# A change to a kernel

A Trainium2 kernel in Tile for eight cores. Each change is traced through the code before it is run; then its result is given, and at the end why.

## The inputs

From the reference program:

~~~python
kernel_name = 'mk_macaron_d2_jaxref_r8_421d48'
~~~

The reference program's inputs, by name, type and shape, before any split over the cores:

~~~text
L0_attn_hidden_states: bfloat16 [4, 512, 256]
L0_attn_q_w: bfloat16 [256, 256]
L0_attn_q_b: bfloat16 [256]
L0_attn_k_w: bfloat16 [256, 256]
L0_attn_k_b: bfloat16 [256]
L0_attn_v_w: bfloat16 [256, 256]
L0_attn_v_b: bfloat16 [256]
L0_attn_o_w: bfloat16 [256, 256]
L0_attn_o_b: bfloat16 [256]
L0_ffn_router_w: bfloat16 [32, 256]
L0_ffn_gate_w: bfloat16 [32, 96, 256]
L0_ffn_up_w: bfloat16 [32, 96, 256]
L0_ffn_down_w: bfloat16 [32, 256, 96]
L1_attn_D_param: bfloat16 [256]
L1_attn_log_dt: bfloat16 [256]
L1_attn_A_real_log: bfloat16 [256, 8]
L1_attn_A_imag: bfloat16 [256, 8]
L1_attn_C_re: bfloat16 [256, 8]
L1_attn_C_im: bfloat16 [256, 8]
L1_ffn_gate_w: bfloat16 [8, 256]
L1_ffn_shared_wg: bfloat16 [352, 256]
L1_ffn_shared_wu: bfloat16 [352, 256]
L1_ffn_shared_wd: bfloat16 [256, 352]
L1_ffn_exp_wg: bfloat16 [8, 176, 256]
L1_ffn_exp_wu: bfloat16 [8, 176, 256]
L1_ffn_exp_wd: bfloat16 [8, 256, 176]
~~~

## The kernel

This version passes the check below.

~~~python
import numpy as np
import ml_dtypes
from concourse import mybir
from concourse.masks import make_identity
AX = ("core_a", "core_b", "hbm")
BF = mybir.dt.bfloat16
HF = mybir.dt.float16
F32 = mybir.dt.float32
ACT = mybir.ActivationFunctionType
OP = mybir.AluOpType
GROUPS = [list(range(8))]
def input_shard_spec():
    return {
        "L0_attn_hidden_states": (None, AX, None),
        "L0_attn_q_w": (AX, None),
        "L0_attn_k_w": (AX, None),
        "L0_attn_v_w": (AX, None),
        "L0_attn_o_w": (AX, None),
        "L0_ffn_gate_w": (AX, None, None),
        "L0_ffn_up_w": (AX, None, None),
        "L0_ffn_down_w": (AX, None, None),
        "L1_ffn_shared_wg": (AX, None),
        "L1_ffn_shared_wu": (AX, None),
        "L1_ffn_shared_wd": (None, AX),
        "L1_ffn_exp_wg": (AX, None, None),
        "L1_ffn_exp_wu": (AX, None, None),
        "L1_ffn_exp_wd": (AX, None, None),
    }
def kernel(tc, ins, outs):
    from contextlib import ExitStack
    with ExitStack() as es:
        build(tc, ins, outs, es)
class Op:
    def __init__(self, eng, cost, fn, lat, table, takes, bias):
        self.eng, self.cost, self.fn, self.lat = eng, cost, fn, lat
        self.table, self.takes, self.bias = table, takes, bias
        self.deps, self.users = [], []
        self.path = 0.0
        self.locks = None
        self.delay = 0.0
        self.end = None
class Slots:
    def __init__(self, n):
        self.free = [0.0] * n
class Plan:
    LAT = {"PE": 0.2, "ACT": 0.19, "DVE": 0.13, "POOL": 0.1, "DQ": 0.35, "SP": 0.0, "IN": 0.0}
    def __init__(self):
        self.ops = []
        self.writers, self.readers = {}, {}
        self.slot_users = {}
        self.bias = 0.0
    def op(self, eng, cost, fn=None, r=(), w=(), table=None, takes=None, after=(), lat=None, bias=None):
        o = Op(eng, cost, fn, self.LAT[eng] if lat is None else lat, table, takes, self.bias if bias is None else bias)
        deps = set(after)
        for k in r:
            deps.update(self.writers.get(k, ()))
        for k in w:
            deps.update(self.writers.get(k, ()))
            deps.update(self.readers.get(k, ()))
        for k in r:
            self.readers.setdefault(k, []).append(o)
        for k in w:
            self.writers[k] = [o]
            self.readers[k] = []
        for k in (*r, *w):
            if k in self.slot_users:
                self.slot_users[k].append(o)
        if takes is not None:
            self.slot_users[takes[1]] = [o]
        o.deps = list(deps)
        for d in deps:
            d.users.append(o)
        self.ops.append(o)
        return o
    def schedule(self):
        for o in reversed(self.ops):
            o.path = o.cost + max((u.path + o.lat for u in o.users), default=0.0)
        for o in self.ops:
            o.prio = o.path + o.bias
        left = {o: len(o.deps) for o in self.ops}
        avail = [o for o in self.ops if not o.deps]
        free = {}
        table, lock = None, None
        held = {k: list(v) for k, v in self.slot_users.items()}
        holder = {}
        order = []
        while avail:
            best = None
            per = {}
            for o in avail:
                t = 0.0
                for d in o.deps:
                    t = max(t, d.end + (d.lat if d.eng != o.eng or o.eng not in ("PE", "DQ") else 0.0))
                t += o.delay
                if o.takes is not None:
                    f = min(o.takes[0].free)
                    if f == float("inf"):
                        continue
                    t = max(t, f)
                if lock is not None and o.table == "silu":
                    continue
                ready = t
                if o.table is not None and o.table != table:
                    ready = t - 1.283
                st = max(free.get(o.eng, 0.0), ready)
                per.setdefault(o.eng, []).append((st, t, o))
            for e, c in per.items():
                t0 = min(x[0] for x in c)
                win = 0.12 if e != "PE" else 0.06
                st, t, o = max((x for x in c if x[0] <= t0 + (0.3 if x[2].prio > 2000 else win)), key=lambda x: x[2].prio)
                while True:
                    fits = [x for x in c if x[0] < st - 1e-6 and x[0] + x[2].cost <= st + 0.02 and (x[2].table is None or x[2].table == table)]
                    if not fits:
                        break
                    st, t, o = max(fits, key=lambda x: x[2].prio)
                if best is None or st < best[0]:
                    best = (st, t, o)
            assert best is not None, "the plan holds every slot"
            st, t, o = best
            avail.remove(o)
            if o.table is not None:
                if o.table != table:
                    st += 1.283
                    table = o.table
                st = max(st, t)
            if o.locks is not None:
                lock = o.locks or None
            o.start = st
            o.end = st + o.cost
            free[o.eng] = o.end
            if o.takes is not None:
                slots, key = o.takes
                i = slots.free.index(min(slots.free))
                slots.free[i] = float("inf")
                holder[key] = (slots, i)
            for key in list(holder):
                h = held[key]
                if o in h:
                    h.remove(o)
                    if not h:
                        slots, i = holder.pop(key)
                        slots.free[i] = max(u.end + u.lat for u in self.slot_users[key])
            order.append(o)
            for u in o.users:
                left[u] -= 1
                if not left[u]:
                    avail.append(u)
        assert len(order) == len(self.ops)
        order.sort(key=lambda o: o.start)
        return order
class Buf:
    def __init__(self, make):
        self.make, self.tile = (make, None) if callable(make) else (None, make)
    def __getitem__(self, i):
        if self.tile is None:
            self.tile = self.make()
        return self.tile[i]
def build(tc, ins, outs, es):
    nc = tc.nc
    V, S, P, T, SY = nc.vector, nc.scalar, nc.gpsimd, nc.tensor, nc.sync
    es.enter_context(tc.manual_schedule())
    const = es.enter_context(tc.sbuf_pool(name="const", bufs=1))
    work = es.enter_context(tc.sbuf_pool(name="work", bufs=6))
    pg_pool = es.enter_context(tc.psum_pool(name="pg", bufs=2))
    pu_pool = es.enter_context(tc.psum_pool(name="pu", bufs=2))
    px_pool = es.enter_context(tc.psum_pool(name="px", bufs=1))
    pm_pool = es.enter_context(tc.psum_pool(name="pm", bufs=2))
    slots = {"pg": Slots(2), "pu": Slots(2), "pm": Slots(2), "sg": Slots(8), "h1": Slots(8), "h": Slots(12)}
    pools = {"pg": pg_pool, "pu": pu_pool, "pm": pm_pool, "sg": work, "h1": work, "h": work}
    plan = Plan()
    plan.bias = 5000.0
    op = plan.op
    uid = [0]
    def st(shape, dt, name=None):
        uid[0] += 1
        return Buf(const.tile(list(shape), dt, name=f"{name or 't'}_{uid[0]}"))
    def rot(kind, shape, dt):
        b = Buf(lambda: pools[kind].tile(list(shape), dt, name=kind, **({"bufs": len(slots[kind].free)} if pools[kind] is work else {})))
        return b, (slots[kind], b)
    gn = st([128, 3, 256], BF, "gn")
    un = st([128, 3, 256], BF, "un")
    xin = st([128, 2, 256], BF, "xin")
    dn = st([128, 2, 4, 96], BF, "dn")
    rn = st([40, 256], BF, "rn")
    sel = st([128, 8, 128], HF, "sel")
    an = st([128, 256], BF, "an")
    bias = st([128, 4, 256], BF, "bias")
    gn1 = st([128, 2, 2, 256], BF, "gn1")
    dn1 = st([128, 2, 220], BF, "dn1")
    cst = st([128, 38], BF, "cst")
    sv = st([128, 2, 2], BF, "sv")
    sm = st([128, 4, 2, 8], BF, "sm")
    sel_np = (np.arange(32)[:, None] == (np.arange(1024) // 32)[None, :]).astype(np.float16)
    sel_d = nc.inline_tensor(sel_np, name="sel")
    cst_np = np.zeros((128, 38), np.float32)
    pp = np.arange(128)
    cst_np[:, 0:32] = (pp[:, None] % 32 // 16 == np.arange(32)[None, :] // 16)
    cst_np[:, 32:34] = (pp[:, None] % 32 // 16 == np.arange(2)[None, :])
    cst_np[:, 34:38] = (pp[:, None] // 32 == np.arange(4)[None, :])
    cst_d = nc.inline_tensor(cst_np.astype(ml_dtypes.bfloat16), name="cst")
    gsr = ins["L0_ffn_gate_w"][:, :, :].flatten_outer_dims().rearrange("(p c) h -> p c h", p=128)
    usr = ins["L0_ffn_up_w"][:, :, :].flatten_outer_dims().rearrange("(p c) h -> p c h", p=128)
    SY.dma_start(out=xin[:], in_=ins["L0_attn_hidden_states"][:, :, :].flatten_outer_dims().rearrange("(s p) h -> p s h", s=2))
    S.dma_start(out=gn[:, 0], in_=gsr[:, 0])
    SY.dma_start(out=un[:, 0], in_=usr[:, 0])
    S.dma_start(out=gn[:, 1:3], in_=gsr[:, 1:3])
    SY.dma_start(out=un[:, 1:3], in_=usr[:, 1:3])
    SY.dma_start(out=rn[0:32, :], in_=ins["L0_ffn_router_w"][:, :])
    SY.dma_start(out=rn[32:40, :], in_=ins["L1_ffn_gate_w"][:, :])
    idb_t = st([128, 128], BF, "idb")
    make_identity(nc, idb_t[:])
    idb = idb_t[:]
    idh = st([128, 128], HF, "idh")
    V.tensor_copy(out=idh[:], in_=idb)
    warm = st([128, 1], F32, "warm")
    V.memset(warm[:], 0.0)
    S.activation(out=warm[:], in_=warm[:], func=ACT.Silu)
    V.memset(sel[:].rearrange("p r c -> p (r c)"), 0.0)
    SY.dma_start(out=sel[0:32].rearrange("p r c -> p (r c)"), in_=sel_d[:, :])
    negh = st([128, 1], F32, "negh")
    P.memset(negh[:], -0.5)
    idc = st([128, 128], BF, "idc")
    V.tensor_scalar(out=idc[:], in0=idb, scalar1=1.0 / 64, scalar2=None, op0=OP.mult)
    wpad = []
    for s in range(2):
        wq = st([128, 128], HF, "wpad")
        P.memset(wq[:], 0.0)
        wpad.append(wq)
    onesrow = st([128, 128], BF, "onesrow")
    P.memset(onesrow[:], 0.0)
    P.memset(onesrow[0:33, :], 1.0)
    minus1 = st([128, 1], F32, "minus1")
    smallrow = st([128, 128], BF, "smallrow")
    P.memset(smallrow[:], 0.0)
    P.memset(smallrow[0:1, :], 1.0 / 64)
    P.memset(bias[:], 0.0)
    vxs, bds = [], []
    for s in range(2):
        vx = st([128, 2, 8, 34], BF, "vx")
        for b in range(2):
            V.memset(vx[:, b].rearrange("p g c -> p (g c)"), 0.0)
            V.memset(vx[64 * b:64 * b + 64, b, :, 32:34], 1.0)
        vxs.append(vx)
        bd = st([128, 4, 4, 32], BF, "bd")
        bds.append(bd)
    convb = st([128, 2, 448], HF, "convb")
    P.memset(convb[:, :, 0:192], 0.0)
    def load_rest():
        SY.dma_start(out=dn[:, 0], in_=ins["L0_ffn_down_w"][:, 0:128, :].rearrange("e h i -> h e i"))
        SY.dma_start(out=dn[:, 1], in_=ins["L0_ffn_down_w"][:, 128:256, :].rearrange("e h i -> h e i"))
        for j, nm in enumerate(("q", "k", "v", "o")):
            SY.dma_start(out=an[32 * j:32 * j + 32, :], in_=ins[f"L0_attn_{nm}_w"][:, :])
        for j, nm in enumerate(("q", "k", "v", "o")):
            SY.dma_start(out=bias[0:1, j, :], in_=ins[f"L0_attn_{nm}_b"][:].unsqueeze(0))
        SY.dma_start(out=cst[:], in_=cst_d[:, :])
        for j, nm in enumerate(("g", "u")):
            ew = ins[f"L1_ffn_exp_w{nm}"]
            SY.dma_start(out=gn1[:, j, 0, :], in_=ew[0, 0:128, :])
            SY.dma_start(out=gn1[0:48, j, 1, :], in_=ew[0, 128:176, :])
            SY.dma_start(out=gn1[48:92, j, 1, :], in_=ins[f"L1_ffn_shared_w{nm}"][:, :])
        SY.dma_start(out=dn1[:, :, 0:176], in_=ins["L1_ffn_exp_wd"][0].rearrange("(k p) i -> p k i", p=128))
        SY.dma_start(out=dn1[:, :, 176:220], in_=ins["L1_ffn_shared_wd"][:, :].rearrange("(k p) i -> p k i", p=128))
        SY.dma_start(out=sv[:, 0, :], in_=ins["L1_attn_log_dt"][:].rearrange("(k p) -> p k", p=128))
        SY.dma_start(out=sv[:, 1, :], in_=ins["L1_attn_D_param"][:].rearrange("(k p) -> p k", p=128))
        for j, nm in enumerate(("A_real_log", "A_imag", "C_re", "C_im")):
            SY.dma_start(out=sm[:, j], in_=ins[f"L1_attn_{nm}"][:, :].rearrange("(k p) n -> p k n", p=128))
    for i, (key, at) in enumerate((("x", 11.1), ("gn0", 11.4), ("un0", 11.9), ("gn", 12.4), ("rn", 13.0), ("sel", 14.0), ("later", 16.3), ("an", 23.6),
                                   ("bias", 23.7), ("cst", 28.3), ("gn1", 30.5), ("dn1", 31.2), ("sm", 33.5))):
        plan.writers[key] = [op("IN", 0.0, lat=at, bias=1000.0 - i)]
    qw = st([128, 2, 256], BF, "qw")
    g1p = st([128, 2, 2, 14, 128], BF, "g1p")
    gu_all = [st([128, 8, 2, 2, 128], BF, "gu_all") for b in range(3)]
    d_all = [st([128, 8, 256], BF, "d_all") for b in range(3)]
    a_all = st([128, 8, 2, 128], BF, "a_all")
    g1_all = st([128, 8, 2, 2, 220], BF, "g1_all")
    d1_all = st([128, 13, 256], BF, "d1_all")
    d1_last = st([96, 256], BF, "d1_last")
    kvas = [st([128, 8, 136], BF, "kva") for s in range(2)]
    evs = [st([128, 8, 256], BF, "ev") for s in range(2)]
    gu_s = [st([128, 2, 2, 128], BF, "gu_s") for b in range(3)]
    d_s = [st([128, 256], BF, "d_s") for b in range(3)]
    a_s = st([128, 2, 128], BF, "a_s")
    g1_s = st([128, 2, 2, 220], BF, "g1_s")
    d1_t = st([128, 2, 256], BF, "d1_t")
    d1_s = st([16, 14, 256], BF, "d1_s")
    rT = st([128, 2, 40], BF, "rT")
    everything = [*gu_all, *d_all, a_all, g1_all, d1_all, d1_last, *kvas, *evs]
    cc = es.enter_context(tc.collective(replica_groups=GROUPS, shared_outs=[t[:] for t in everything], sems=len(everything) + 5))
    sems = list(cc.sems)
    last_send = [None]
    last_dq = []
    def send(key, src_keys, full, out, src, us, pat="R p f -> S p R f", in_order=True, part=None):
        sem = sems.pop(0)
        def go():
            inc = cc.remote_dma_broadcast_einops(out, src() if callable(src) else src, remote_sem=sem, repeat=pat)
            cc.wait_inc(sem, inc, acquire=[full[:] if part is None else part])
        t = op("POOL", 0.06, go, r=src_keys, lat=0.45, after=[last_send[0]] if in_order and last_send[0] else [])
        last_send[0] = t
        q = op("DQ", us, None, w=[key], after=[t, *last_dq])
        last_dq[:] = [q]
        return q
    def transpose_send(kind, key, parts, width, eng, dst, dst_key, cost, dt=BF, pes=0.06):
        shape, fill, src_keys = parts
        b, takes = rot(kind, shape, dt)
        op("PE", pes * width, lambda: fill(b), r=src_keys, w=[b], takes=takes)
        f = V.tensor_copy if eng == "DVE" else S.copy
        op(eng, cost, lambda: f(out=dst, in_=b[:]), r=[b], w=[dst_key])
    def fill_gu(c):
        def f(b):
            for j, src in enumerate((gn, un)):
                for k in range(2):
                    T.transpose(b[:][:, j, k, :], src[:, c, 128 * k:128 * k + 128], idb)
        return f
    def fill_d(c):
        def f(b):
            for k in range(2):
                T.transpose(b[:][:, k, :], dn[:, k].rearrange("p e (i b) -> p b (e i)", b=3)[:, c], idb)
        return f
    def gu(c):
        transpose_send("pg", None, ([128, 2, 2, 128], fill_gu(c), ["gn" if c else "gn0"]), 4, "DVE", gu_s[c][:], f"gu_s{c}", 0.331, pes=0.12)
        send(f"gu{c}", [f"gu_s{c}"] + ["later"] * (c == 2), gu_all[c], gu_all[c][:].rearrange("p r a k c -> p r (a k c)"), gu_s[c][:].rearrange("p a k c -> p (a k c)"), 2.913)
    def dw(c):
        transpose_send("pm", None, ([128, 2, 128], fill_d(c), ["dn"]), 2, "ACT", d_s[c][:].rearrange("p (k h) -> p k h", k=2), f"d_s{c}", 0.264, pes=0.12)
        send(f"d{c}", [f"d_s{c}"], d_all[c], d_all[c][:], d_s[c][:], 1.456)
    def fill_gu0(src):
        def f(b):
            for k in range(2):
                T.transpose(b[:][:, k, :], src[:, 0, 128 * k:128 * k + 128], idb)
        return f
    for j, (nm, src) in enumerate((("gn0", gn), ("un0", un))):
        transpose_send("pg", None, ([128, 2, 128], fill_gu0(src), [nm]), 2, "DVE", gu_s[0][:, j], f"gu_s0{j}", 0.2, pes=0.12)
        send(f"gu0{j}", [f"gu_s0{j}"], gu_all[0], gu_all[0][:, :, j].rearrange("p r k c -> p r (k c)"), gu_s[0][:, j].rearrange("p k c -> p (k c)"), 1.456, part=gu_all[0][:, :, j])
    op("DVE", 0.06, lambda: V.memset(dn[:, :, 0, 0:1], 0.0), r=["gu_s01"], w=["dn_go"])
    pd, tkd = rot("pu", [128, 4, 128], F32)
    def spin():
        for i in range(4):
            T.matmul(pd[:][:, i, :], lhsT=idb, rhs=idb, start=True, stop=True)
    op("PE", 0.43, spin, r=["un0"], w=[pd], takes=tkd)
    ld = op("SP", 1.0, load_rest, r=["dn_go"])
    last_dq[:] = [op("DQ", 1.1, None, w=["dn"], after=[ld, *last_dq], lat=1.0)]
    plan.bias = 2900.0
    gu(1)
    gu(2)
    dw(0)
    dw(1)
    dw(2)
    def fill_r(b):
        for k in range(2):
            T.transpose(b[:][:, k, :], rn[:, 128 * k:128 * k + 128], idb[0:40, 0:40])
    plan.bias = 2900.0
    transpose_send("pm", None, ([128, 2, 40], fill_r, ["rn"]), 2, "DVE", rT[:], "rT", 0.106)
    def fill_a(b):
        for k in range(2):
            T.transpose(b[:][:, k, :], an[:, 128 * k:128 * k + 128], idb)
    transpose_send("pm", None, ([128, 2, 128], fill_a, ["an"]), 2, "ACT", a_s[:], "a_s", 0.264)
    send("a", ["a_s"], a_all, a_all[:].rearrange("p r k c -> p r (k c)"), a_s[:].rearrange("p k c -> p (k c)"), 1.456)
    op("POOL", 0.55, lambda: P.tensor_copy(out=qw[:].rearrange("p k (r c) -> p k r c", r=8), in_=a_all[:, :, :, 0:32].rearrange("p r k c -> p k r c")), r=["a"], w=["qw"])
    plan.bias = 950.0
    def fill_g1(j):
        def f(b):
            for k in range(2):
                T.transpose(b[:][:, k, 0:128], gn1[:, j, 0, 128 * k:128 * k + 128], idb)
                T.transpose(b[:][:, k, 128:220], gn1[0:92, j, 1, 128 * k:128 * k + 128], idb[0:92, 0:92])
        return f
    for j in range(2):
        transpose_send("pm", None, ([128, 2, 220], fill_g1(j), ["gn1"]), 4, "ACT", g1_s[:, j], f"g1_s{j}", 0.418)
    b_d1, tk = rot("pm", [128, 2, 256], BF)
    def fill_d1():
        for k in range(2):
            T.transpose(b_d1[:][:, 0, 128 * k:128 * k + 128], dn1[:, k, 0:128], idb)
            T.transpose(b_d1[:][0:92, 1, 128 * k:128 * k + 128], dn1[:, k, 128:220], idb)
    def copy_d1():
        S.copy(out=d1_t[:, 0, :], in_=b_d1[:][:, 0, :])
        S.copy(out=d1_t[0:92, 1, :], in_=b_d1[:][0:92, 1, :])
    def dma_d1():
        for b in range(14):
            m = 16 if b < 13 else 12
            q = 16 * (b % 8)
            SY.dma_start(out=d1_s[0:m, b, :], in_=d1_t[q:q + m, b // 8, :])
    op("PE", 0.25, fill_d1, r=["dn1"], w=[b_d1], takes=tk)
    op("ACT", 0.53, copy_d1, r=[b_d1], w=["d1_t"])
    op("SP", 7.0, dma_d1, r=["d1_t"], w=["d1_s"], lat=3.0)
    def arrange(j, k, b0, b1):
        def f():
            P.tensor_copy(
                out=g1p[:, j, k, b0:b1, :].rearrange("p b (r c) -> p b r c", r=8),
                in_=g1_all[:, :, j, k, 16 * b0:16 * b1].rearrange("p r (b c) -> p b r c", b=b1 - b0))
        return f
    def arrange_last(j, k):
        def f():
            P.tensor_copy(out=g1p[:, j, k, 13, 0:96].rearrange("p (r c) -> p r c", r=8), in_=g1_all[:, :, j, k, 208:220])
        return f
    def send_d1(after):
        last_send[0] = after
        send("d1", ["d1_s"], d1_all, d1_all[:].rearrange("p b h -> p (b h)"), d1_s[:, 0:13, :].rearrange("p b h -> p (b h)"), 2.367, pat="R p f -> S (R p) f")
        send("d1l", ["d1_s"], d1_last, d1_last[:], d1_s[0:12, 13, :], 0.137, pat="R p f -> S (R p) f")
    def arrange_all(after):
        for b0, b1 in ((11, 13), (0, 4), (4, 8), (8, 11)):
            for j in range(2):
                for k in range(2):
                    op("POOL", 0.06 + 0.125 * (b1 - b0), arrange(j, k, b0, b1), r=["g1"], after=[after], w=[("g1p", j, k, b0)])
                    if b0 == 11:
                        op("POOL", 0.2, arrange_last(j, k), r=["g1"], after=[after], w=[("g1p", j, k, 13)])
    smf, svf = st((128, 4, 2, 8), F32), st((128, 2, 2), F32)
    dt_, ar, re, er = st((128, 2), F32), st((128, 2, 8), F32), st((128, 2, 8), F32), st((128, 2, 8), F32)
    ang, rnd, cs, z = (st((128, 2, 2, 8), F32) for _ in range(4))
    nr, t1, t2, c1, c2, mr, mi, q1, q2, inv = (st((128, 2, 8), F32) for _ in range(10))
    wr, wi, taps = st((128, 4, 2, 8), F32), st((128, 4, 2, 8), F32), st((128, 4, 2), F32)
    diag = st([128, 4, 2, 128], HF, "diag")
    MAGIC = 12582912.0
    PI = 3.1415925
    dtb = dt_[:].unsqueeze(2).to_broadcast([128, 2, 8])
    def tt(o, a, b, f):
        P.tensor_tensor(out=o, in0=a, in1=b, op=f)
    def ts(o, a, s1, s2, f0, f1):
        P.tensor_scalar(out=o, in0=a, scalar1=s1, scalar2=s2, op0=f0, op1=f1)
    def pool(cost, *fs, r=(), w=(), after=()):
        def go():
            for f in fs:
                f()
        return op("POOL", cost, go, r=["tapq", *r], w=["tapq", *w], after=after)
    op("POOL", 0.35, lambda: (P.tensor_copy(out=smf[:], in_=sm[:]), P.tensor_copy(out=svf[:], in_=sv[:])), r=["sm"], w=["smf"])
    def exps_a():
        S.activation(out=dt_[:], in_=svf[:, 0, :], func=ACT.Exp)
        S.activation(out=ar[:], in_=smf[:, 0], func=ACT.Exp)
    def exps_b():
        S.activation(out=er[:], in_=re[:], func=ACT.Exp, scale=-1.0)
    ai, cr, ci = smf[:, 1], smf[:, 2], smf[:, 3]
    def cmul(orr, oi, a_r, a_i, b_r, b_i):
        pool(0.55, lambda: tt(t1[:], a_r, b_r, OP.mult), lambda: tt(t2[:], a_i, b_i, OP.mult))
        pool(0.55, lambda: tt(orr, t1[:], t2[:], OP.subtract), lambda: tt(t1[:], a_r, b_i, OP.mult))
        pool(0.55, lambda: tt(t2[:], a_i, b_r, OP.mult), lambda: tt(oi, t1[:], t2[:], OP.add))
    def tap_ops(after):
        plan.bias = 0.0
        pool(0.5, lambda: tt(ang[:, 1], smf[:, 1], dtb, OP.mult),
             lambda: ts(ang[:, 0], ang[:, 1], float(np.pi / 2), 0.0, OP.add, OP.add), r=["exps_a"], after=[after])
        pool(0.5, lambda: ts(rnd[:], ang[:], float(1 / (2 * np.pi)), MAGIC, OP.mult, OP.add),
             lambda: ts(rnd[:], rnd[:], -MAGIC, float(-2 * np.pi), OP.add, OP.mult))
        pool(0.6, lambda: tt(ang[:], ang[:], rnd[:], OP.add), lambda: ts(ang[:], ang[:], PI, -PI, OP.min, OP.max))
        op("ACT", 0.12, lambda: S.activation(out=cs[:], in_=ang[:], func=ACT.Sin), r=["tapq"], w=["sin"], table="silu")
        pool(0.5, lambda: tt(z[:], cs[:], er[:].unsqueeze(1).to_broadcast([128, 2, 2, 8]), OP.mult),
             lambda: ts(nr[:], z[:, 0], -1.0, 0.0, OP.add, OP.add), r=["sin", "exps_b"])
        cmul(c1[:], c2[:], cr, ci, nr[:], z[:, 1])
        pool(0.4, lambda: ts(mr[:], ar[:], -1.0, 0.0, OP.mult, OP.add), lambda: ts(mi[:], ai, -1.0, 0.0, OP.mult, OP.add))
        cmul(q1[:], q2[:], c1[:], c2[:], mr[:], mi[:])
        pool(0.6, lambda: tt(t1[:], ar[:], ar[:], OP.mult), lambda: tt(t2[:], ai, ai, OP.mult), lambda: tt(t1[:], t1[:], t2[:], OP.add))
        op("DVE", 0.17, lambda: V.reciprocal(out=inv[:], in_=t1[:]), r=["tapq"], w=["inv"])
        pool(0.4, lambda: tt(wr[:, 0], q1[:], inv[:], OP.mult), lambda: tt(wi[:, 0], q2[:], inv[:], OP.mult), r=["inv"])
        for j in range(3):
            cmul(wr[:, j + 1], wi[:, j + 1], wr[:, j], wi[:, j], z[:, 0], z[:, 1])
        def total():
            V.tensor_reduce(out=taps[:], in_=wr[:], axis=mybir.AxisListType.X, op=OP.add)
            V.tensor_scalar(out=taps[:], in0=taps[:], scalar1=2.0 / 64, scalar2=None, op0=OP.mult)
            V.scalar_tensor_tensor(out=taps[:, 0, :], in0=svf[:, 1, :], scalar=1.0 / 64, in1=taps[:, 0, :], op0=OP.mult, op1=OP.add)
        op("DVE", 0.6, total, r=["tapq"], w=["taps"])
        for j in range(4):
            for k in range(2):
                def mk(j=j, k=k):
                    P.tensor_scalar(out=diag[:, j, k, :], in0=idh[:], scalar1=taps[:, j, k:k + 1], scalar2=0.0, op0=OP.mult, op1=OP.add)
                op("POOL", 0.34, mk, r=["taps"], w=[("diag", j, k)])
        plan.bias = chain_bias(1)
    phase = [0]
    stats = [None, None]
    normed = [None, None]
    def chain_bias(s):
        return 3000.0 - 500.0 * s
    xp = [Buf(px_pool.tile([128, 256], F32, name=f"xp{s}")) for s in range(2)]
    x = [(xin[:, 0, :], "x", 1.0), (xin[:, 1, :], "x", 1.0)]
    def accumulate(s, lhsT, rhs, start=False):
        T.matmul(xp[s][:], lhsT=lhsT, rhs=rhs, start=start, stop=True, skip_group_check=True)
    def residual(s):
        x[s] = (xp[s][:], xp[s], 1.0 / 64)
    def layernorm_T(s, dst, dst_key, eng="ACT"):
        xa, xk, scale = x[s]
        s6, mv, ve, rs = st([128, 6], F32), st([128, 2], F32), st([128, 1], F32), st([128, 1], F32)
        xn = st([128, 256], HF, "xn")
        op("DVE", 0.335, lambda: V.bn_stats(out=s6[:], in_=xa), r=[xk], w=[s6])
        op("DVE", 0.075, lambda: V.bn_aggr(out=mv[:], in_=s6[:]), r=[s6], w=[mv])
        op("DVE", 0.069, lambda: V.tensor_scalar(out=ve[:], in0=mv[:, 1:2], scalar1=1e-5 * scale * scale, scalar2=None, op0=OP.add), r=[mv], w=[ve])
        stats[s] = op("POOL", 0.505, lambda: P.tensor_tensor(out=rs[:], in0=ve[:], in1=negh[:], op=OP.pow), r=[ve], w=[rs])
        normed[s] = op("DVE", 0.323 if xk == "x" else 0.45, lambda: V.tensor_scalar(out=xn[:], in0=xa, scalar1=mv[:, 0:1], scalar2=rs[:], op0=OP.subtract, op1=OP.mult), r=[xk, mv, rs], w=[xn])
        b, takes = rot("pm", [128, 2, 128], HF)
        def tr():
            for k in range(2):
                T.transpose(b[:][:, k, :], xn[:, 128 * k:128 * k + 128], idh[:])
        op("PE", 0.13, tr, r=[xn], w=[b], takes=takes)
        if eng == "ACT":
            op("ACT", 0.264, lambda: S.copy(out=dst, in_=b[:]), r=[b], w=[dst_key])
        else:
            op("DVE", 0.2, lambda: V.tensor_copy(out=dst, in_=b[:]), r=[b], w=[dst_key])
    def norm(s, eng="ACT"):
        xT = st([128, 2, 128], HF, "xT")
        layernorm_T(s, xT[:], xT, eng)
        return xT
    def router(xT, n0, n):
        b, takes = rot("pm", [128, n], F32)
        def mm():
            for k in range(2):
                T.matmul(b[:], lhsT=xT[:, k, :], rhs=rT[:, k, n0:n0 + n], start=k == 0, stop=k == 1)
        op("PE", 0.06, mm, r=[xT, "rT"], w=[b], takes=takes)
        l = st([128, n], F32, "l")
        op("DVE", 0.09, lambda: V.tensor_copy(out=l[:], in_=b[:]), r=[b], w=[l])
        return l
    def route0(s, xT):
        pl = router(xT, 0, 32)
        m8, nb, sm_ = st([128, 8], F32), st([128, 1], F32), st([128, 1], F32)
        th, dd, ee, em = (st([128, 32], F32) for _ in range(4))
        op("DVE", 0.1, lambda: V.max(out=m8[:], in_=pl[:]), r=[pl], w=[m8])
        op("DVE", 0.07, lambda: V.tensor_scalar(out=nb[:], in0=m8[:, 0:1], scalar1=-0.5, scalar2=None, op0=OP.mult), r=[m8], w=[nb])
        op("ACT", 0.171, lambda: S.activation(out=th[:], in_=pl[:], func=ACT.Tanh, bias=nb[:], scale=0.5), r=[pl, nb], w=[th])
        op("DVE", 0.085, lambda: V.tensor_scalar(out=dd[:], in0=th[:], scalar1=-1.0, scalar2=1.0, op0=OP.mult, op1=OP.add), r=[th], w=[dd])
        op("DVE", 0.269, lambda: V.reciprocal(out=dd[:], in_=dd[:]), r=[dd], w=[dd])
        op("DVE", 0.102, lambda: V.scalar_tensor_tensor(out=ee[:], in0=th[:], scalar=1.0, in1=dd[:], op0=OP.add, op1=OP.mult), r=[th, dd], w=[ee])
        op("DVE", 0.163, lambda: V.scalar_tensor_tensor(out=em[:], in0=pl[:], scalar=m8[:, 3:4], in1=ee[:], op0=OP.is_ge, op1=OP.mult, accum_out=sm_[:]), r=[pl, m8, ee], w=[em])
        op("DVE", 0.075, lambda: V.reciprocal(out=sm_[:], in_=sm_[:]), r=[em], w=[sm_])
        w = wpad[s]
        op("DVE", 0.146, lambda: V.tensor_scalar(out=w[:, 0:32], in0=em[:], scalar1=sm_[:], scalar2=None, op0=OP.mult), r=[em, sm_], w=[w])
        b, takes = rot("pm", [128, 128], HF)
        wT = st([128, 128], HF, "wT")
        op("PE", 0.06, lambda: T.transpose(b[:], w[:], idh[:]), r=[w], w=[b], takes=takes)
        op("DVE", 0.131, lambda: V.tensor_copy(out=wT[:], in_=b[:]), r=[b], w=[wT])
        wb = st([128, 8, 128], HF, "wb")
        for hf in range(2):
            def half(hf=hf):
                pw, takes = rot("pm", [128, 4, 128], F32)
                def mm():
                    for r in range(4):
                        T.matmul(pw[:][:, r, :], lhsT=sel[:, 4 * hf + r, :], rhs=wT[:], start=True, stop=True)
                op("PE", 0.25, mm, r=[wT, "sel"], w=[pw], takes=takes)
                op("ACT", 0.478, lambda: S.copy(out=wb[:, 4 * hf:4 * hf + 4, :], in_=pw[:]), r=[pw], w=[(wb, hf)])
            half()
        return wb
    def ffn0(s):
        xT = norm(s, "DVE" if phase[0] == 4 else "ACT")
        plan.bias = 1500.0 - 100.0 * s
        wb = route0(s, xT)
        plan.bias = 1000.0 - 100.0 * phase[0]
        for g in range(6):
            def group(g=g, b=g // 2, hf=g % 2):
                pg, tg = rot("pg", [128, 4, 128], F32)
                pu, tu = rot("pu", [128, 4, 128], F32)
                sg, ts_ = rot("sg", [128, 4, 128], HF)
                h1, t1_ = rot("h1", [128, 4, 128], HF)
                h, th_ = rot("h", [128, 4, 128], HF)
                def mm(pd, j):
                    def f():
                        for r in range(4):
                            for k in range(2):
                                T.matmul(pd[:][:, r, :], lhsT=gu_all[b][:, 4 * hf + r, j, k, :], rhs=xT[:, k, :], start=k == 0, stop=k == 1)
                    return f
                def down():
                    for r in range(4):
                        accumulate(s, h[:][:, r, :], d_all[b][:, 4 * hf + r, :])
                op("PE", 0.53, mm(pg, 0), r=[xT, f"gu{b}" if b else "gu00"], w=[pg], takes=tg)
                op("ACT", 0.478, lambda: S.activation(out=sg[:], in_=pg[:], func=ACT.Silu), r=[pg], w=[sg], takes=ts_, table="silu")
                op("PE", 0.53, mm(pu, 1), r=[xT, f"gu{b}" if b else "gu01"], w=[pu], takes=tu)
                op("DVE", 0.602, lambda: V.scalar_tensor_tensor(out=h1[:], in0=sg[:], scalar=1.0 / 128, in1=pu[:], op0=OP.mult, op1=OP.mult), r=[sg, pu], w=[h1], takes=t1_)
                op("DVE", 0.335, lambda: V.tensor_tensor(out=h[:], in0=h1[:], in1=wb[:, 4 * hf:4 * hf + 4, :], op=OP.mult), r=[h1, (wb, hf)], w=[h], takes=th_)
                op("PE", 0.53, down, r=[h, f"d{b}"], w=[xp[s]])
            group()
        plan.bias = chain_bias(s)
        residual(s)
    def ffn1(s, last=False):
        xT = norm(s, "DVE" if last and s else "ACT")
        plan.bias = 1500.0 - 100.0 * s
        pl = router(xT, 32, 8)
        m8, sm_, th, em = st([128, 8], F32), st([128, 1], F32), st([128, 8], F32), st([128, 8], F32)
        w = st([128, 8, 16], HF, "w1")
        wb = st([128, 128], HF, "wb1")
        op("DVE", 0.08, lambda: V.max(out=m8[:], in_=pl[:]), r=[pl], w=[m8])
        op("ACT", 0.12, lambda: S.activation(out=th[:], in_=pl[:], func=ACT.Tanh, scale=0.5), r=[pl], w=[th])
        op("DVE", 0.07, lambda: V.tensor_scalar(out=th[:], in0=th[:], scalar1=1.0, scalar2=None, op0=OP.add), r=[th], w=[th])
        op("DVE", 0.14, lambda: V.scalar_tensor_tensor(out=em[:], in0=pl[:], scalar=m8[:, 1:2], in1=th[:], op0=OP.is_ge, op1=OP.mult, accum_out=sm_[:]), r=[pl, m8, th], w=[em])
        op("DVE", 0.07, lambda: V.tensor_scalar(out=sm_[:], in0=sm_[:], scalar1=2e-20, scalar2=None, op0=OP.add), r=[em], w=[sm_])
        op("DVE", 0.075, lambda: V.reciprocal(out=sm_[:], in_=sm_[:]), r=[sm_], w=[sm_])
        op("DVE", 0.2, lambda: V.tensor_scalar(out=w[:], in0=em[:].unsqueeze(2).to_broadcast([128, 8, 16]), scalar1=sm_[:], scalar2=2.5, op0=OP.mult, op1=OP.mult), r=[em, sm_], w=[w])
        pw, takes = rot("pm", [128, 128], HF)
        op("PE", 0.06, lambda: T.transpose(pw[:], w[:].rearrange("p e c -> p (e c)"), idh[:]), r=[w], w=[pw], takes=takes)
        op("DVE", 0.131, lambda: V.tensor_copy(out=wb[:], in_=pw[:]), r=[pw], w=[wb])
        plan.bias = 1000.0 - 100.0 * phase[0]
        for b0, nb in ((11, 3), (0, 4), (4, 4), (8, 3)):
            def group(b0=b0, nb=nb):
                pg, tg = rot("pg", [128, 4, 128], F32)
                pu, tu = rot("pu", [128, 4, 128], F32)
                sg, ts_ = rot("sg", [128, 4, 128], HF)
                h1, t1_ = rot("h1", [128, 4, 128], HF)
                parts = [(128, 0, nb)] if b0 != 11 else [(128, 0, 2), (96, 2, 3)]
                def mm(pd, j):
                    def f():
                        for c in range(nb):
                            b = b0 + c
                            m = 16 if b < 13 else 12
                            for k in range(2):
                                T.matmul(pd[:][0:8 * m, c, :], lhsT=g1p[:, j, k, b, 0:8 * m], rhs=xT[:, k, :], start=k == 0, stop=k == 1)
                    return f
                def silu():
                    for np_, c0, c1_ in parts:
                        S.activation(out=sg[:][0:np_, c0:c1_, :], in_=pg[:][0:np_, c0:c1_, :], func=ACT.Silu)
                def mul():
                    for np_, c0, c1_ in parts:
                        V.scalar_tensor_tensor(out=h1[:][0:np_, c0:c1_, :], in0=sg[:][0:np_, c0:c1_, :], scalar=1.0 / 128, in1=pu[:][0:np_, c0:c1_, :], op0=OP.mult, op1=OP.mult)
                keys = lambda j: [("g1p", j, k, b0) for k in range(2)] + ([("g1p", j, k, 13) for k in range(2)] if b0 == 11 else [])
                op("PE", 0.133 * nb, mm(pg, 0), r=[xT, *keys(0)], w=[pg], takes=tg)
                op("ACT", 0.06 + 0.105 * nb, silu, r=[pg], w=[sg], takes=ts_, table="silu")
                op("PE", 0.133 * nb, mm(pu, 1), r=[xT, *keys(1)], w=[pu], takes=tu)
                op("DVE", 0.07 + 0.133 * nb, mul, r=[sg, pu], w=[h1], takes=t1_)
                if b0 != 11:
                    h, th_ = rot("h", [128, 4, 128], HF)
                    op("DVE", 0.07 + 0.067 * nb, lambda: V.tensor_tensor(out=h[:][:, 0:nb, :], in0=h1[:][:, 0:nb, :], in1=wb[:].unsqueeze(1).to_broadcast([128, nb, 128]), op=OP.mult), r=[h1, wb], w=[h], takes=th_)
                else:
                    h = h1
                def down():
                    for c in range(nb):
                        b = b0 + c
                        if b < 13:
                            accumulate(s, h[:][:, c, :], d1_all[:, b, :])
                        else:
                            accumulate(s, h[:][0:96, c, :], d1_last[:])
                op("PE", 0.133 * nb, down, r=[h, "d1", "d1l"], w=[xp[s]])
            group()
        plan.bias = chain_bias(s)
        residual(s)
    def ones():
        V.memset(bias[32:33, 0:2, :], 1.0)
        V.memset(minus1[:], -1.0)
    def attn(s):
        if s == 0:
            op("DVE", 0.5, ones, r=["gu1"], w=["ones"], bias=0.0)
        xT = norm(s, "DVE")
        vx = vxs[s]
        pk, tk = rot("pm", [128, 256], F32)
        pv, tv = rot("pm", [128, 256], F32)
        pq, tq = rot("pu", [128, 256], F32)
        def k_bias():
            T.matmul(pk[:], lhsT=onesrow[:], rhs=bias[:, 1, :], start=True, stop=False)
        def k_mm():
            for k in range(2):
                T.matmul(pk[:], lhsT=xT[:, k, :], rhs=a_all[:, :, k, 32:64], start=False, stop=k == 1)
        def v_mm():
            T.matmul(pv[:], lhsT=onesrow[:], rhs=bias[:, 2, :], start=True, stop=False)
            for k in range(2):
                T.matmul(pv[:], lhsT=xT[:, k, :], rhs=a_all[:, :, k, 64:96], start=False, stop=k == 1)
        def q_bias():
            T.matmul(pq[:][:, 0:128], lhsT=bias[:, 0, 0:128], rhs=onesrow[:], start=True, stop=False)
        def q_mm():
            for m in range(2):
                o = pq[:][:, 128 * m:128 * m + 128]
                if m:
                    T.matmul(o, lhsT=bias[:, 0, 128 * m:128 * m + 128], rhs=onesrow[:], start=True, stop=False)
                for k in range(2):
                    T.matmul(o, lhsT=qw[:, k, 128 * m:128 * m + 128], rhs=xT[:, k, :], start=False, stop=k == 1)
        ek, kt, eq = st([128, 256], BF, "ek"), st([128, 256], BF, "kt"), st([128, 256], BF, "eq")
        qt = st([128, 2, 128], BF, "qt")
        op("PE", 0.15, k_bias, r=["bias", "ones"], w=[pk], takes=tk, after=[stats[s]])
        q0 = op("PE", 0.07, q_bias, r=["bias", "ones"], w=[pq], takes=tq, after=[stats[s]])
        pre = op("ACT", 0.1, lambda: S.activation(out=warm[:], in_=warm[:], func=ACT.Exp), w=["warm"], table="exp", after=[normed[s], q0])
        pre.locks = "exp"
        pre.delay = 0.8
        op("PE", 0.3, k_mm, r=[xT, "a"], w=[pk])
        def exps():
            S.activation(out=ek[:], in_=pk[:], func=ACT.Exp, bias=minus1[:])
        def v_fin():
            for b in range(2):
                sl = slice(64 * b, 64 * b + 64)
                S.copy(out=vx[sl, b, :, 0:32], in_=pv[:][sl, :].rearrange("p (g c) -> p g c", g=8))
        def exps_q():
            S.activation(out=eq[:], in_=pq[:], func=ACT.Exp, bias=minus1[:])
            (exps_b if s else exps_a)()
        op("ACT", 0.264, exps, r=[pk], w=[ek], table="exp", after=[pre])
        op("PE", 0.4, v_mm, r=[xT, "a", "bias"], w=[pv], takes=tv)
        op("PE", 0.33, q_mm, r=[xT, "qw", "bias"], w=[pq])
        ov = op("ACT", 0.53, v_fin, r=[pv], w=[vx])
        op("ACT", 0.264 + (0.1 if s else 0.2), exps_q, r=[pq, "smf"] + (["re"] if s else []), w=[eq, "exps_b" if s else "exps_a"], table="exp", after=[pre]).locks = ""
        if s == 0:
            op("POOL", 0.17, lambda: tt(re[:], ar[:], dtb, OP.mult), r=["exps_a"], w=["re"])
        def kfin():
            V.scalar_tensor_tensor(out=kt[:], in0=pk[:], scalar=1.0, in1=ek[:], op0=OP.max, op1=OP.min)
        def qfin():
            V.scalar_tensor_tensor(out=qt[:].rearrange("p m t -> p (m t)"), in0=pq[:], scalar=1.0, in1=eq[:], op0=OP.max, op1=OP.min)
        op("DVE", 0.335, kfin, r=[ek, pk], w=[kt])
        op("DVE", 0.335, qfin, r=[eq, pq], w=[qt])
        kvp = st([128, 4, 34], BF, "kvp")
        pkv, tkv = rot("pm", [128, 4, 34], F32)
        def kv_mm():
            for b in range(2):
                for m in range(2):
                    for g in range(4):
                        T.matmul(pkv[:][32 * g:32 * g + 32, 2 * b + m, :], lhsT=kt[:, 128 * m + 32 * g:128 * m + 32 * g + 32], rhs=vx[:, b, 4 * m + g, :], start=True, stop=True)
        op("PE", 0.25, kv_mm, r=[kt, vx], w=[pkv], takes=tkv)
        op("DVE", 0.21, lambda: V.tensor_tensor(out=kvp[:], in0=pkv[:], in1=cst[:, 0:34].unsqueeze(1).to_broadcast([128, 4, 34]), op=OP.mult), r=[pkv, "cst"], w=[kvp])
        kva = kvas[s]
        send(kva, [kvp], kva, kva[:], kvp[:].rearrange("p a c -> p (a c)"), 0.751, in_order=False)
        if s == 0:
            plan.bias = 950.0
            send("g1", ["g1_s0", "g1_s1"], g1_all, g1_all[:].rearrange("p r a k c -> p r (a k c)"), g1_s[:].rearrange("p a k c -> p (a k c)"), 5.006)
            plan.bias = chain_bias(s)
        else:
            plan.bias = 700.0
            kv_sent = last_send[0]
            send_d1(kv_sent)
            arrange_all(kv_sent)
            tap_ops(kv_sent)
        ps, tps = rot("pm", [128, 4, 34], F32)
        bd = bds[s]
        def total():
            for r in range(8):
                T.matmul(ps[:].rearrange("p a c -> p (a c)"), lhsT=idb, rhs=kva[:, r, :], start=r == 0, stop=r == 7)
        bz = st([128, 4, 4, 2], BF, "bz")
        gm = cst[:, 34:38].unsqueeze(1).unsqueeze(3)
        def spread_z():
            V.tensor_tensor(out=bz[:], in0=ps[:][:, :, 32:34].unsqueeze(2).to_broadcast([128, 4, 4, 2]), in1=gm.to_broadcast([128, 4, 4, 2]), op=OP.mult)
        def spread():
            V.tensor_tensor(out=bd[:], in0=ps[:][:, :, 0:32].unsqueeze(2).to_broadcast([128, 4, 4, 32]), in1=gm.to_broadcast([128, 4, 4, 32]), op=OP.mult)
        op("PE", 0.55, total, r=[kva], w=[ps], takes=tps)
        op("DVE", 0.1, spread_z, r=[ps, "cst"], w=[bz])
        op("DVE", 0.6, spread, r=[ps, "cst", bz], w=[bd])
        pz, tpz = rot("pm", [128, 2, 8], F32)
        pn, tpn = rot("pm", [128, 2, 4, 32], F32)
        rz = st([128, 8, 2], F32)
        at = st([128, 2, 128], BF, "at")
        atT = st([128, 2, 128], BF, "atT")
        def denom():
            for m in range(2):
                for b in range(2):
                    T.matmul(pz[:][64 * b:64 * b + 64, m], lhsT=qt[:, m, 64 * b:64 * b + 64], rhs=bz[:, 2 * b + m].rearrange("p g c -> p (g c)"), start=True, stop=True)
        def numer():
            for m in range(2):
                for b in range(2):
                    T.matmul(pn[:][64 * b:64 * b + 64, m].rearrange("p g c -> p (g c)"), lhsT=qt[:, m, 64 * b:64 * b + 64], rhs=bd[:, 2 * b + m].rearrange("p g c -> p (g c)"), start=True, stop=True)
        op("PE", 0.07, denom, r=[qt, bz], w=[pz], takes=tpz)
        op("DVE", 0.081, lambda: V.tensor_scalar(out=rz[:], in0=pz[:].rearrange("p m (g c) -> p (m g) c", g=4), scalar1=1e-6, scalar2=64.0, op0=OP.add, op1=OP.mult), r=[pz], w=[rz])
        op("DVE", 0.169, lambda: V.reciprocal(out=rz[:], in_=rz[:]), r=[rz], w=[rz])
        op("PE", 0.15, numer, r=[qt, bd], w=[pn], takes=tpn)
        op("DVE", 0.335, lambda: V.tensor_tensor(
            out=at[:].rearrange("p m (g h e) -> p (m g) h e", g=4, h=2),
            in0=pn[:].rearrange("p m g (h e) -> p (m g) h e", h=2),
            in1=rz[:].unsqueeze(3).to_broadcast([128, 8, 2, 16]), op=OP.mult), r=[pn, rz], w=[at])
        pt, tpt = rot("pm", [128, 2, 128], BF)
        def tr():
            for m in range(2):
                T.transpose(pt[:][:, m, :], at[:, m, :], idb)
        op("PE", 0.13, tr, r=[at], w=[pt], takes=tpt)
        op("DVE", 0.2, lambda: V.tensor_copy(out=atT[:], in_=pt[:]), r=[pt], w=[atT])
        def out_bias():
            accumulate(s, smallrow[:], bias[:, 3, :])
        def out_mm():
            for m in range(2):
                accumulate(s, atT[:, m, :], a_all[:, :, m, 96:128])
        op("PE", 0.15, out_bias, r=["bias", at], w=[xp[s]])
        op("PE", 0.3, out_mm, r=[atT, "a"], w=[xp[s]])
        residual(s)
    def conv(s):
        layernorm_T(s, convb[:, :, 192 + 128 * s:320 + 128 * s], ("convb", s), "DVE" if s else "ACT")
        nj = 2 + 2 * s
        def mm():
            for k in range(2):
                for j in range(nj):
                    o = 192 + 128 * s - 64 * j
                    T.matmul(xp[s][:, 128 * k:128 * k + 128], lhsT=convb[:, k, o:o + 128], rhs=diag[:, j, k, :], start=False, stop=True, skip_group_check=True)
        op("PE", 0.133 * nj, mm, r=[("convb", q) for q in range(s + 1)] + [("diag", j, k) for j in range(nj) for k in range(2)], w=[xp[s]])
        residual(s)
    def gather(s):
        ev = evs[s]
        xo = st([128, 256], BF, "xo")
        op("DVE", 0.335, lambda: V.tensor_scalar(out=xo[:], in0=xp[s][:], scalar1=64.0, scalar2=None, op0=OP.mult), r=[xp[s]], w=[xo])
        n = 32 if s else 64
        for b in range(128 // n):
            def piece(b=b):
                sl = slice(n * b, n * b + n)
                q = n * b % 64
                dst = outs[0][2 * s + n * b // 64].rearrange("(r s) h -> s r h", r=8)[q:q + n]
                send((ev, b), [xo], ev, ev[sl], xo[sl, :], 0.728 * n / 64, in_order=False, part=ev[sl])
                op("SP", 0.5, lambda: SY.dma_start(out=dst, in_=ev[sl]), r=[(ev, b)], lat=3.0)
            piece()
    plan.bias = 2000.0
    for s in range(2):
        op("PE", 0.12, lambda s=s: accumulate(s, idc[:], xin[:, s, :], True), r=["x"], w=[xp[s]])
    gens = (ffn0, attn, ffn0, ffn1, conv, lambda s: ffn1(s, True), gather)
    for i, layer in enumerate(gens):
        for s in range(2):
            plan.bias = chain_bias(s)
            phase[0] = 2 * i + s
            layer(s)
    def keep_clock(gap):
        kind = next((k for k in ("pm", "pg", "pu") if held[k] == 0), None)
        if kind is None:
            return
        t = pools[kind].tile([128, 4, 128], F32, name=kind)
        for i in range(int(0.55 * gap / 0.06)):
            T.matmul(t[:, i % 4, :], lhsT=idb, rhs=idb, start=True, stop=True)
    order = plan.schedule()
    held = {"pg": 0, "pu": 0, "pm": 0}
    kinds = {id(v): k for k, v in slots.items()}
    left, bufs_of = {}, {}
    for key, users in plan.slot_users.items():
        left[key] = len(users)
        for o in users:
            bufs_of.setdefault(o, []).append(key)
    t = pg_pool.tile([128, 4, 128], F32, name="pg")
    for i in range(18):
        T.matmul(t[:, i % 4, :], lhsT=idb, rhs=idb, start=True, stop=True)
    busy = 11.3
    for o in order:
        if o.eng == "PE":
            if o.start - busy > 0.6:
                keep_clock(o.start - busy)
            busy = o.end
        if o.takes is not None and kinds[id(o.takes[0])] in held:
            held[kinds[id(o.takes[0])]] += 1
            o.takes[1].kind = kinds[id(o.takes[0])]
        if o.fn is not None:
            o.fn()
        for key in bufs_of.get(o, ()):
            left[key] -= 1
            if not left[key] and getattr(key, "kind", None):
                held[key.kind] -= 1
~~~

## The check

Each version is built for the chip and then run in the instruction-level simulator with its race detector on. The run must end, and the outputs must be finite and agree with the reference within bounds. A version can fail by a data race, a semaphore race, a deadlock, NaN or inf, wrong values, a read of memory that it has not written, or a refusal by the build. The simulator fills memory that was never written with NaN and refuses most reads of bytes that still belong to an earlier tile. Tile gives a tile its slot at its first write; tiles of one tag take their slots in the order in which the code first writes them, while other ready work may be reordered; a deadlock over slots is found when the kernel is built. The race detector takes semaphore waits and drains, with what follows from them, as order. Queue order serves between TensorE's matmuls and transposes, except in the row-tile case below; on another engine it does not order a compute instruction's write after an earlier compute instruction's read, whatever the distance. It also counts as data races, when nothing orders them, two engines on one PSUM bank and 32-partition quadrant, reads included; two matmuls from different row tiles of one tiling mode into one bank and quadrant; and two Pool instructions in which different Q7 cores both read or both write the same 16 partitions, the cores being counted from each operand's start partition. A wait on an engine's compute instruction covers its earlier compute instructions. Most reads of SBUF or PSUM bytes last written under another tensor's name are refused, padding included.

## Change 1, to the kernel above

~~~diff
--- before.py
+++ after.py
@@ -236,10 +236,8 @@
     P.memset(bias[:], 0.0)
     vxs, bds = [], []
     for s in range(2):
-        vx = st([128, 2, 8, 34], BF, "vx")
-        for b in range(2):
-            V.memset(vx[:, b].rearrange("p g c -> p (g c)"), 0.0)
-            V.memset(vx[64 * b:64 * b + 64, b, :, 32:34], 1.0)
+        vx = st([128, 8, 34], BF, "vx")
+        V.memset(vx[:, :, 32:34], 1.0)
         vxs.append(vx)
         bd = st([128, 4, 4, 32], BF, "bd")
         bds.append(bd)
@@ -660,16 +658,14 @@
         def exps():
             S.activation(out=ek[:], in_=pk[:], func=ACT.Exp, bias=minus1[:])
         def v_fin():
-            for b in range(2):
-                sl = slice(64 * b, 64 * b + 64)
-                S.copy(out=vx[sl, b, :, 0:32], in_=pv[:][sl, :].rearrange("p (g c) -> p g c", g=8))
+            S.copy(out=vx[:, :, 0:32], in_=pv[:].rearrange("p (g c) -> p g c", g=8))
         def exps_q():
             S.activation(out=eq[:], in_=pq[:], func=ACT.Exp, bias=minus1[:])
             (exps_b if s else exps_a)()
         op("ACT", 0.264, exps, r=[pk], w=[ek], table="exp", after=[pre])
         op("PE", 0.4, v_mm, r=[xT, "a", "bias"], w=[pv], takes=tv)
         op("PE", 0.33, q_mm, r=[xT, "qw", "bias"], w=[pq])
-        ov = op("ACT", 0.53, v_fin, r=[pv], w=[vx])
+        ov = op("ACT", 0.264, v_fin, r=[pv], w=[vx])
         op("ACT", 0.264 + (0.1 if s else 0.2), exps_q, r=[pq, "smf"] + (["re"] if s else []), w=[eq, "exps_b" if s else "exps_a"], table="exp", after=[pre]).locks = ""
         if s == 0:
             op("POOL", 0.17, lambda: tt(re[:], ar[:], dtb, OP.mult), r=["exps_a"], w=["re"])
@@ -685,7 +681,7 @@
             for b in range(2):
                 for m in range(2):
                     for g in range(4):
-                        T.matmul(pkv[:][32 * g:32 * g + 32, 2 * b + m, :], lhsT=kt[:, 128 * m + 32 * g:128 * m + 32 * g + 32], rhs=vx[:, b, 4 * m + g, :], start=True, stop=True)
+                        T.matmul(pkv[:][32 * g:32 * g + 32, 2 * b + m, :], lhsT=kt[64 * b:64 * b + 64, 128 * m + 32 * g:128 * m + 32 * g + 32], rhs=vx[64 * b:64 * b + 64, 4 * m + g, :], tile_position=(64 * b, 32 * g), start=True, stop=True)
         op("PE", 0.25, kv_mm, r=[kt, vx], w=[pkv], takes=tkv)
         op("DVE", 0.21, lambda: V.tensor_tensor(out=kvp[:], in0=pkv[:], in1=cst[:, 0:34].unsqueeze(1).to_broadcast([128, 4, 34]), op=OP.mult), r=[pkv, "cst"], w=[kvp])
         kva = kvas[s]
~~~

### Trace

1. The hunks in order.
   - Setup: `vx` shrinks from `[128, 2, 8, 34]` to `[128, 8, 34]` BF in `const`. The four VectorE memsets per loop trip (two zero fills, two one fills) become two in all, one per `s`, each `V.memset(vx[:, :, 32:34], 1.0)`.
   - `v_fin`: two half-partition `S.copy` calls become one copy of `pv` (a "pm" slot, one PSUM bank) into `vx[:, :, 0:32]`. Its planned cost goes from 0.53 to 0.264.
   - `kv_mm`: both operands are cut to partitions `64 * b:64 * b + 64`, `vx` loses its `b` index, and `tile_position=(64 * b, 32 * g)` is added. The output `pkv[32g:32g+32, 2b+m, :]`, also one "pm" slot, is unchanged.
   - No semaphore, collective or pool tag is edited.

2. Is every byte of the new `vx` written before `kv_mm` reads it? A row holds 8 groups of 34. The memset writes columns 32 and 33 of each group on all 128 partitions, and `v_fin` writes columns 0 to 31 of each group on all 128. Together that is 34 of 34 in every group. The reads are `vx[64b:64b+64, 4m+g, :]`; with m in 0..1 and g in 0..3 the index 4m+g runs 0 to 7. First trip: b=0, m=0, g=0 reads rows 0–63, group 0. Middle: b=0, m=1, g=3 reads rows 0–63, group 7. Last: b=1, m=1, g=3 reads rows 64–127, group 7. All of it lies in written bytes under the name `vx`. No unwritten read here.

3. Does anything still depend on the removed zeros? In the old form `vx[:, b]` was zero on the other batch's 64 rows, so a 128-row contraction summed only rows 64b to 64b+63. The new contraction covers exactly those rows: `kt[64b:64b+64, ...]` against `vx[64b:64b+64, ...]`. The two ones columns still give the sum of `kt` over the batch's tokens, twice. The mask `cst[:, 0:34]` and the `kvp` layout do not change, so the intended values are the same. The arithmetic closes as equal.

4. Is the new `S.copy` legal? The output is `[128, 8, 32]` BF in SBUF, with a step of 34 elements between groups. The input is `pv` `[128, 256]` F32 viewed as `[128, 8, 32]`. ScalarE may read PSUM and write SBUF, and both operands start at partition 0. `pv` is written by `v_mm`, which `r=[pv]` orders ahead in the plan, and PE to ACT is a tile dependency that Tile turns into a semaphore wait. The memset of `vx` columns precedes on VectorE and touches disjoint columns; the matmul reads both and is ordered by Tile after both writers.

5. Does the lower cost change slots? `Plan.schedule` uses 0.264 only to choose issue order. The dependencies, `takes` and `locks` are untouched. Slot sequencing in the pools follows the order in which the code is emitted, and `held` is derived from the same users. No new cycle of waits is visible. `vx` takes fewer bytes, so space does not grow.

6. Are the matmul operands consistent with `tile_position`? For b=1, g=2: `lhsT` and `rhs` start at SBUF partition 64, the output starts at PSUM partition 64, and the position is (64, 64). The Trainium skill (TensorE: Matmul & The Clock Gate) asks that the row come from where the operands start and the column from where the output starts, at 0, 32, 64 or 96. All eight (b, g) pairs comply. K=64 and M=32 imply a tile of 64 rows by 32 columns. Whether the builder takes a 64 by 32 tile is not shown by the printed lines; row and column groups are independent masks, which speaks for it.

7. What do the accumulate flags do? Each matmul has `start=True, stop=True`, with output columns disjoint in the free dimension: slot 2b+m takes fp32 columns 34(2b+m) to 34(2b+m)+33. A later `start=True` in a quadrant clears only bits, not data, and nothing accumulates afterwards. The values survive on this account.

8. Which bank and quadrants does each row tile write? `pkv` is `[128, 4, 34]` F32, 4·34·4 = 544 bytes per partition, so it lies in a single 2 KiB bank. With b=0 the row tile starts at row 0, and the eight matmuls write quadrants 0,1,2,3 twice, at columns 0–33 (m=0) and 34–67 (m=1). With b=1 the row tile starts at row 64, and eight more write quadrants 0,1,2,3 twice, at columns 68–101 and 102–135. So quadrant 0 of that one bank is written from row tile 0 (b=0, g=0) and from row tile 64 (b=1, g=0). The same holds for g=1, 2 and 3. Both sets use the same tile size, hence one tiling mode.

9. Is there an order between the two sets? The suspicion: can (b=0, m=1, g=0) and (b=1, m=0, g=0) overlap? Between them the loop emits only other matmuls of the same `kv_mm` function. The whole function is a single plan op on PE, so no other engine's instruction and no `wait` stands inside it. `kt` and `vx` are complete before the first matmul of the function needs them: one `kfin` and one `v_fin` write both halves, so no new semaphore wait falls between b=0 and b=1. Only queue order remains. The check states that queue order serves TensorE except across row tiles, and counts two matmuls from different row tiles of one mode into one bank and quadrant as a data race. The Trainium skill (PSUM — Partial Sum Buffer) says that different row tiles may not access one bank at the same time and that software must synchronize them; such pairs raise a collision or give wrong sums.

10. Did the old code escape this? There K was 128 for every matmul, so every tile started at row 0 and the 32-column tiles differed only in column position. Different column tiles write different quadrants, which is allowed. The exposure is new with `64 * b` as the row position. Tile's dependency tracking gives two TensorE instructions queue order only, so it adds no wait.

11. The remaining readers: the VectorE multiply reads `pkv` after the last matmul through a semaphore, so it does not meet a write in flight. `kva`, `total` and the rest of attention are untouched.

12. Weighing. The row-tile conflict in `kv_mm` is present for s=0 and s=1 on any schedule, since the sixteen matmuls are emitted together with nothing between them. A refusal of the 64 by 32 tile by the build would come earlier but is only possible, with no printed line behind it. Values, coverage and space all close. The forecast is a data race: row tiles 0 and 64 writing the same bank and quadrant of `pkv` unordered.

Verdict before the run: it fails with a data race (chance of passing: 5 in 100).

### Result

The version failed with a data race.

~~~text
concourse.bass_interp.WorkerRaceCondition: Worker process crashed during simulation: 1 (exit code 1), 3 (exit code 1), 4 (exit code 1), 5 (exit code 1), 6 (exit code 1), 7 (exit code 1), 8 (exit code 1)
Worker 1 raised bass_rust.PsumBankConflict: PSUM bank conflict (core 0): PE WRITE(pm_907) and the earlier PE WRITE(pm_907) both use PSUM bank 7, partitions 0-31, and nothing orders them: the earlier instruction is PE instruction #622 and engine PE is only synchronized with PE instructions through #586. PSUM collision: two Tensor Engine matmuls from different row tiles (stationary operands at SBUF partitions 0 and 64, tiling mode 64x32) write the same PSUM bank quadrant (partitions 0-31 and 0-31) without ordering. The PE array runs different row tiles of one tiling mode concurrently; on trn2 th [cut]
Prior Instruction I-912 :  PE Matmult out=[dt.float32@pm_907_set+34:[[136, 32], [1, 34]]] in=[dt.bfloat16@vx_24_162_set+136:[[272, 64], [1, 34]], dt.bfloat16@kt_119_265_set+128:[[256, 64], [1, 32]]] start_tensor_calc=True stop_tensor_calc=True tile_size=(64, 32) tile_position=(0, 0) ldweights=False  layer=timed_kernel
Current Instruction I-916 :  PE Matmult out=[dt.float32@pm_907_set+68:[[136, 32], [1, 34]]] in=[dt.bfloat16@vx_24_162_set+17408:[[272, 64], [1, 34]], dt.bfloat16@kt_119_265_set+16384:[[256, 64], [1, 32]]] start_tensor_calc=True stop_tensor_calc=True tile_size=(64, 32) tile_position=(64, 0) ldweights=False  layer=timed_kernel
Prior Instruction Traceback:
File "kernel.py", line 32, in kernel
build(tc, ins, outs, es)
File "kernel.py", line 808, in build
o.fn()
File "kernel.py", line 684, in kv_mm
T.matmul(pkv[:][32 * g:32 * g + 32, 2 * b + m, :], lhsT=kt[64 * b:64 * b + 64, 128 * m + 32 * g:128 * m + 32 * g + 32], rhs=vx[64 * b:64 * b + 64, 4 * m + g, :], tile_position=(64 
~~~

## Trying a fix

Steps 8 and 9 found it. In the message, I-912 is b=0, m=1, g=0 (row tile 0, `pm_907` offset 34) and I-916 is b=1, m=0, g=0 (row tile 64, offset 68), both in bank 7, partitions 0-31. Each `b` needs its own PSUM tile.

~~~diff
--- before.py
+++ after.py
@@ -677,14 +677,16 @@
         op("DVE", 0.335, qfin, r=[eq, pq], w=[qt])
         kvp = st([128, 4, 34], BF, "kvp")
-        pkv, tkv = rot("pm", [128, 4, 34], F32)
-        def kv_mm():
-            for b in range(2):
+        def kv_half(b):
+            pkv, tkv = rot("pm", [128, 2, 34], F32)
+            def kv_mm():
                 for m in range(2):
                     for g in range(4):
-                        T.matmul(pkv[:][32 * g:32 * g + 32, 2 * b + m, :], lhsT=kt[64 * b:64 * b + 64, 128 * m + 32 * g:128 * m + 32 * g + 32], rhs=vx[64 * b:64 * b + 64, 4 * m + g, :], tile_position=(64 * b, 32 * g), start=True, stop=True)
-        op("PE", 0.25, kv_mm, r=[kt, vx], w=[pkv], takes=tkv)
-        op("DVE", 0.21, lambda: V.tensor_tensor(out=kvp[:], in0=pkv[:], in1=cst[:, 0:34].unsqueeze(1).to_broadcast([128, 4, 34]), op=OP.mult), r=[pkv, "cst"], w=[kvp])
+                        T.matmul(pkv[:][32 * g:32 * g + 32, m, :], lhsT=kt[64 * b:64 * b + 64, 128 * m + 32 * g:128 * m + 32 * g + 32], rhs=vx[64 * b:64 * b + 64, 4 * m + g, :], tile_position=(64 * b, 32 * g), start=True, stop=True)
+            op("PE", 0.125, kv_mm, r=[kt, vx], w=[pkv], takes=tkv)
+            op("DVE", 0.14, lambda: V.tensor_tensor(out=kvp[:, 2 * b:2 * b + 2, :], in0=pkv[:], in1=cst[:, 0:34].unsqueeze(1).to_broadcast([128, 2, 34]), op=OP.mult), r=[pkv, "cst"], w=[(kvp, b)])
+        for b in range(2):
+            kv_half(b)
         kva = kvas[s]
-        send(kva, [kvp], kva, kva[:], kvp[:].rearrange("p a c -> p (a c)"), 0.751, in_order=False)
+        send(kva, [(kvp, 0), (kvp, 1)], kva, kva[:], kvp[:].rearrange("p a c -> p (a c)"), 0.751, in_order=False)
         if s == 0:
             plan.bias = 950.0
~~~

Two live `pm` tiles lie in different banks; if the second half takes the first's slot instead, its matmuls wait for the VectorE read, which orders the row tiles. Each half fills `kvp` columns 2b and 2b+1, and the send waits for both. `pm` still has two slots, and each half releases its slot after one read, so no cycle of slots appears. The remaining risk is the shifted plan order and a fault in later code that the race hid. Chance of passing: 87 in 100.

The patched version passed the check.

The run confirms that the patched version passes: the half-row contraction, the single copy in `v_fin` and the values hold in the simulator. It was not run on a chip. The patch cures the fault, since each row tile has its own PSUM tile and a reused slot waits for its VectorE read. The change is kept whole; given up are a second "pm" tile and one more VectorE multiply per `s`.

## Why change 1 failed

The rule comes from the check and the Trainium skill's PSUM page: TensorE queue order does not order two matmuls from different row tiles of one tiling mode that write one bank and quadrant. Before the change both operands used all 128 partitions, with zeros in `vx` on the other batch's rows, so no second row tile existed. The hazard is real on a chip: the page reports error 1004 measured at 4 or more fp32 columns per matmul, and these have 34.

The trace in hindsight. The forecast was right, and steps 8 and 9 decided it; step 9 named the very pair in the message.

Step 5 is too narrow: "uses 0.264 only to choose issue order". The cost also sets `o.end`, hence later `o.start` values, and the build passes `o.start - busy` to `keep_clock`, which may allocate a "pm", "pg" or "pu" tile and issues `int(0.55 * gap / 0.06)` matmuls. This did not bear on the failure.

Step 6 left the 64 by 32 tile open; the message shows `tile_size=(64, 32)` built and simulated. Step 12's claim for s=1 follows from the same code but was not run separately, since the run stopped at the first conflict. The failing run did not reach the values argued in step 3; the patched version, which keeps the same contraction, passed with them.

To carry over. When a change splits a matmul's contraction into partition ranges that start in different row tiles, such as 0 and 64, check that row tiles of one tiling mode do not write one PSUM bank and quadrant without a wait or an explicit drain that orders them; disjoint columns and TensorE queue order do not separate them, while one PSUM tile per row tile does.
